# A change to a kernel

A Trainium2 kernel in Tile. Each change is traced through the code before it is run; then its result is given, and at the end why.

## The inputs

From the reference program:

~~~python
kernel_name = 'mk_seq_postln_d1_jaxref_r4_4c2e28'
~~~

The reference program's inputs, by name, type and shape:

~~~text
L0_attn_X: float32 [4, 2048, 256]
L0_attn_Wq: float32 [256, 256]
L0_attn_bq: float32 [256]
L0_attn_Wk: float32 [256, 256]
L0_attn_bk: float32 [256]
L0_attn_Wv: float32 [256, 256]
L0_attn_bv: float32 [256]
L0_ffn_router_w: float32 [256, 16]
L0_ffn_router_bias: float32 [16]
L0_ffn_expert_gate_w: float32 [15, 256, 128]
L0_ffn_expert_up_w: float32 [15, 256, 128]
L0_ffn_expert_down_w: float32 [15, 128, 256]
L0_ffn_conv_w: float32 [128, 256, 3]
L0_ffn_shared_up_w: float32 [256, 128]
L0_ffn_shared_down_w: float32 [128, 256]
~~~

## The kernel

This version passes the check below. Parts that the changes do not touch are left out, as marked.

~~~python
from contextlib import ExitStack
import concourse.bass as bass
import concourse.tile as tile
from concourse import mybir
from concourse.bass import ds
from concourse.masks import make_identity
from concourse._compat import with_exitstack
F32 = mybir.dt.float32
I32 = mybir.dt.int32
U32 = mybir.dt.uint32
AF = mybir.ActivationFunctionType
ALU = mybir.AluOpType
# ... lines 13 to 15 left out
P = 128
B, L, D = 4, 2048, 256
# ... lines 18 to 22 left out
E, NI = 16, 128
TB = 512
# ... lines 25 to 33 left out
    ident = pool.tile([P, P], F32, tag="ident", name="ident")
# ... lines 35 to 44 left out
        nc.vector.tensor_scalar(f, f, float(mul), None, op0=ALU.mult)
# ... lines 46 to 61 left out
    eps = pool.tile([P, 1], F32, tag="eps", name="eps")
# ... lines 63 to 71 left out
    def at_row(name, pairs, other=0.0):
# ... lines 73 to 89 left out
    turn = pool.tile([P, P], F32, tag="turn", name="turn")
    for a in range(2):
        half = slice(64 * a, 64 * a + 64)
# ... lines 93 to 111 left out
    c.update(ident=ident, j64=j64, base=base, modd=modd, meven=meven, iota=iota, eps=eps)
# ... lines 113 to 115 left out
    ident = c["ident"]
    with ExitStack() as st:
        wp = st.enter_context(tc.tile_pool(name="a_w", bufs=1))
        p2 = st.enter_context(tc.tile_pool(name="a_2", bufs=3))
# ... lines 120 to 138 left out
        for ch in range(NCHUNK):
# ... lines 140 to 143 left out
            xT = p2.tile([P, 2, TB], F32, tag="xT", name=f"xT{ch}")
# ... lines 145 to 179 left out
    ident, iota = c["ident"], c["iota"]
# ... lines 181 to 183 left out
        p2 = st.enter_context(tc.tile_pool(name="b_2", bufs=2))
# ... lines 185 to 192 left out
        for half in range(2):
# ... lines 194 to 225 left out
        norm = p1.tile([P, 32, NB], F32, tag="norm", name="norm")
        nc.vector.tensor_tensor(norm, low, bcast(rm, NB), op=ALU.subtract)
        lowe = p1.tile([P, 32, NB], F32, tag="lowe", name="lowe")
        nc.scalar.activation(lowe, norm, AF.Exp)
        nc.vector.tensor_tensor(norm, norm, rep(band, 32), op=ALU.add)
# ... lines 231 to 246 left out
        at = p1.tile([P, NSEL], U32, tag="at", name="at")
# ... lines 248 to 252 left out
        pos = p1.tile([P, NSEL], F32, tag="pos", name="pos")
# ... lines 254 to 288 left out
        nc.vector.tensor_copy(keep["rows"], codeT[:, 0:2, :, :])
# ... lines 290 to 310 left out
        nc.vector.tensor_tensor(norm, norm, bcast(thr2, NB), op=ALU.is_lt)
# ... lines 312 to 358 left out
        pg = st.enter_context(tc.tile_pool(name="c_g", bufs=3))
        p1 = st.enter_context(tc.tile_pool(name="c_1", bufs=1))
        p2 = st.enter_context(tc.tile_pool(name="c_2", bufs=2))
# ... lines 362 to 422 left out
            s["tiles"].append((sb, vt))
# ... lines 424 to 434 left out
            mt = p2.tile([P, 8, 33], F32, tag="mt", name=f"mt{g}")
# ... lines 436 to 440 left out
            sb, vt = s["tiles"][tp]
# ... lines 442 to 557 left out
        last = None
        for g in range(17):
            s = {"tiles": []}
# ... lines 561 to 585 left out
def prepare(tc, c, kf, x, weights, dram, nd, keep):
    nc = tc.nc
    ident = c["ident"]
    pe, dve, act, pool, sp = (
        InOrder(tc, e) for e in (nc.tensor, nc.vector, nc.scalar, nc.gpsimd, nc.sync)
    )
    with ExitStack() as st:
        wp = st.enter_context(tc.tile_pool(name="a_w", bufs=1))
        p1 = st.enter_context(tc.tile_pool(name="b_1", bufs=1))
        p2 = st.enter_context(tc.tile_pool(name="a_2", bufs=2))
        p4 = st.enter_context(tc.tile_pool(name="a_4", bufs=4))
# ... lines 597 to 599 left out
        pst = st.enter_context(tc.tile_pool(name="b_ps", bufs=1, space=PSUM))
# ... lines 601 to 607 left out
        for ch in range(3):
# ... lines 609 to 633 left out
        xT = wp.tile([P, 2, NT], F32, tag="xT", name="xT")
        xsum = wp.tile([P, 2, B * NB], F32, tag="xsum", name="xsum")
        def turn(ch):
            tok = slice(ch * TB, (ch + 1) * TB)
            xt = xts.pop(ch)
            for kc in range(2):
                pt = ps_t.tile([P, TB], F32, tag="pt", name=f"pt{ch}_{kc}")
                for j in range(4):
                    pe.transpose(
                        pt[:, j * P : (j + 1) * P], xt[:, j, kc * P : (kc + 1) * P], ident
                    )
                act.copy(xT[:, kc, tok], pt)
            dve.tensor_reduce(
                xsum[:, :, ch * 16 : ch * 16 + 16],
                xT[:, :, tok].rearrange("p k (n q) -> p k n q", q=BLK),
                axis=AX.X,
                op=ALU.add,
            )
# ... lines 652 to 694 left out
        for half in range(2):
# ... lines 696 to 710 left out
        norm = p1.tile([P, 32, NB], F32, tag="norm", name="norm")
# ... lines 712 to 825 left out
            at = p1.tile([P, R8], U32, tag="at", name="at")
# ... lines 827 to 832 left out
            pos = p1.tile([P, 2, R8], F32, tag="pos", name="pos")
# ... lines 834 to 950 left out
            dve.tensor_copy(keep["rows"][:, 0:2], coded[:, 0:2])
# ... lines 952 to 999 left out
        for ch in range(NCHUNK):
# ... lines 1001 to 1033 left out
def attend(tc, c, dram, keep, att, fills):
    nc = tc.nc
    ident = c["ident"]
    pe, dve, act, pool, sp = (
        InOrder(tc, e) for e in (nc.tensor, nc.vector, nc.scalar, nc.gpsimd, nc.sync)
    )
    def matmul(*args, **kw):
        return pe.matmul(*args, start=True, stop=True, **kw)
    rows_of = [dram[n].rearrange("n (h d) q -> (n h) (d q)", d=HD) for n in ("tabq", "tabk", "tabv")]
    NU = L // 256
    NX = L // P + 1
    NX0 = NX // 2 + 1
    GALL = 4 * B
    with ExitStack() as st:
        p1 = st.enter_context(tc.tile_pool(name="c_1", bufs=1))
        p2 = st.enter_context(tc.tile_pool(name="c_2", bufs=2))
        p3 = st.enter_context(tc.tile_pool(name="c_3", bufs=3))
        dp = st.enter_context(tc.tile_pool(name="c_d", bufs=1, space=DRAM))
        ps4 = st.enter_context(tc.tile_pool(name="c_p4", bufs=1, space=PSUM))
        ps2 = st.enter_context(tc.tile_pool(name="c_p2", bufs=1, space=PSUM))
        ps1 = st.enter_context(tc.tile_pool(name="c_p1", bufs=1, space=PSUM))
        NQ = 3
        KW = L + P
# ... lines 1057 to 1081 left out
        NO = 2
# ... lines 1083 to 1138 left out
            pa = ps4.tile([P, 4, 512], F32, tag="pa", name=f"pm{g}_{u}")
# ... lines 1140 to 1160 left out
            mt = p2.tile([32, P], F32, tag="mt", name=f"mt{g}_{h}")
# ... lines 1162 to 1169 left out
            pa = ps4.tile([P, 4, 512], F32, tag="pa", name=f"ps{g}_{u}")
# ... lines 1171 to 1219 left out
        tiles = {}
# ... lines 1221 to 1266 left out
                d["pa"] = ps2.tile([P, 2, 8, 2, 32], F32, tag="px", name=f"pS{k}")
# ... lines 1268 to 1446 left out
        def store_low(n):
            lv = keep["lw"].rearrange("p (c o b) x -> p b c o x", c=4, o=2)
# ... lines 1449 to 1455 stand in the diff
        def load_low(g, cc):
            b, i = g // 4, g % 4
            if cc == 0:
                groups[g]["lt"] = p1.tile([P, 16, 4, 18], F32, tag="lt", name=f"lt{g}")
            sp.dma_start(
# ... lines 1461 to 1519 left out
        TURN = 2 * NU
        plan = [[] for _ in range(TURN * (GALL + 3))]
        def put(slot, f, *args):
            plan[slot].append((f, args))
        OWN = {
            0: (0, 3, (6, 9, 10, 13)),
            1: (4, 7, (11, 14, 15, 18)),
# ... lines 1527 to 1560 stand in the diff
                put(z + scan, off_scan, g - 1)
                put(z + scan + 1, off_weights, g - 1)
                put(z + scale, off_scale, g - 1)
                put(z + at[0] - 2, off_hot, g - 1, 0)
                put(z + at[0] - 1, off_hot, g - 1, 1)
                for part in range(4):
# ... lines 1567 to 1586 stand in the diff
        for n in range(8):
            load(0, n)
        for k in range(NO):
# ... lines 1590 to 1602 left out
        for u in range(TURN // 2 * (GALL + 2)):
# ... lines 1604 to 1613 left out
            for f, args in plan[2 * u]:
                f(*args)
            if 0 <= us < NU * GALL:
                scores(us // NU, us % NU)
            if 0 <= uv < NU * GALL:
# ... lines 1619 to 1645 stand in the diff
    rw, rb, gw, uw, dw, cw, su, sd = w
    pe, dve, act, pool, sp = (
        InOrder(tc, e) for e in (nc.tensor, nc.vector, nc.scalar, nc.gpsimd, nc.sync)
    )
    with ExitStack() as st:
        wp = st.enter_context(tc.tile_pool(name="d_w", bufs=1))
        p1 = st.enter_context(tc.tile_pool(name="d_1", bufs=1))
        dp = st.enter_context(tc.tile_pool(name="d_d", bufs=1, space=DRAM))
        p2 = st.enter_context(tc.tile_pool(name="d_2", bufs=2))
# ... lines 1655 to 1661 stand in the diff
        ys = [dp.tile([TRASH[i], D], F32, tag=f"ys{i}", name=f"ys{i}") for i in range(NSEG)]
        accd = dp.tile([NT, D], F32, tag="accd", name="accd")
        dn = {}
        def load(ch):
            tok = ds(ch * TB, TB)
            d = dn[ch] = {}
            d["x"] = p3.tile([P, 4, D], F32, tag="xt", name=f"dx{ch}")
            sp.dma_start(out=d["x"], in_=x[tok, :].rearrange("(j p) f -> p j f", p=P))
            d["a"] = p3.tile([P, 4, D], F32, tag="at", name=f"da{ch}")
            sp.dma_start(out=d["a"], in_=att[tok, :].rearrange("(j p) f -> p j f", p=P))
        load(0)
        rwt = wp.tile([P, 2, E], F32, tag="rwt", name="rwt")
# ... lines 1674 to 1687 stand in the diff
        pool.affine_select(
            out=before, in_=before, pattern=[[1, P]], compare_op=ALU.is_gt, fill=0.0,
            base=0, channel_multiplier=-1,
        )
        trash = wp.tile([P, 2, max(SEGT)], F32, tag="trash", name="trash")
        pool.iota(
            trash, pattern=[[P, 2], [2 * P, max(SEGT)]], base=0, channel_multiplier=1,
            allow_small_or_imprecise_dtypes=True,
        )
        guw = wp.tile([P, NE, 2, 2 * NI], F32, tag="guw", name="guw")
        dwt = wp.tile([P, NE, D], F32, tag="dwt", name="dwt")
# ... lines 1699 to 1712 left out
            pm = ps_m.tile([P, TB], F32, tag="pm", name=f"pmc{k}")
# ... lines 1714 to 1720 left out
        segs = []
        seg_of = [i for i, n in enumerate(SEGS) for _ in range(n)]
        def begin(i):
            n = SEGT[i]
            def part(pl, tag, dt, k, *dims):
                size = k
                most = k * max(SEGT)
                for q in dims:
                    size, most = size * q, most * q
# ... lines 1730 to 1743 stand in the diff
            return segs[i], 4 * (ch - CH0[i])
        def add(ch):
            d = dn[ch]
            (pool if ch else dve).tensor_tensor(d["x"], d["x"], d["a"], op=ALU.add)
        def stats(z, name):
            s = p3.tile([P, 4, 6], F32, tag="ln_st", name=f"ln_st{name}")
            mv = p3.tile([P, 4, 2], F32, tag="ln_mv", name=f"ln_mv{name}")
            for j in range(4):
# ... lines 1752 to 1766 stand in the diff
            d["ln"] = stats(d["x"], f"a{ch}")
# ... lines 1768 to 1790 stand in the diff
            pm = ps_m.tile([P, TB], F32, tag="pm", name=f"pmr{ch}")
            for j in range(4):
                o = pm[:, j * E : j * E + E]
                for k in range(2):
                    pe.matmul(
# ... lines 1796 to 1803 stand in the diff
            dve.tensor_reduce(sc[:, 0, :], pr, axis=AX.X, op=ALU.max)
            dve.tensor_tensor(pr, pr, bcast(sc[:, 0, :], E), op=ALU.subtract)
            act.activation(pr, pr, AF.Exp)
            d["pr"], d["sc"] = pr, sc
        def gate(ch):
# ... lines 1809 to 1828 stand in the diff
            pr, sc = d["pr"], d["sc"]
            dve.tensor_reduce(sc[:, 1, :], pr, axis=AX.X, op=ALU.add)
            dve.reciprocal(sc[:, 1, :], sc[:, 1, :])
            dve.tensor_tensor(pr, pr, bcast(sc[:, 1, :], E), op=ALU.mult)
            m8 = p2.tile([P, 4, 8], F32, tag="m8", name=f"m8_{ch}")
            i8 = p2.tile([P, 4, 8], U32, tag="i8", name=f"i8_{ch}")
            for j in range(4):
# ... lines 1836 to 1842 stand in the diff
            m8, i8, sc = d["m8"], d["i8"], d["sc"]
            f2 = p2.tile([P, 4, 2], F32, tag="f2", name=f"f2_{ch}")
            dve.tensor_copy(f2, i8[:, :, 0:2])
            dve.tensor_tensor(sc[:, 2, :], m8[:, :, 0], m8[:, :, 1], op=ALU.add)
            dve.tensor_scalar(sc[:, 2, :], sc[:, 2, :], 1e-6, None, op0=ALU.add)
            dve.reciprocal(sc[:, 2, :], sc[:, 2, :])
            for i in range(2):
                o = s["hot"][:, i, :, j0 : j0 + 4]
                dve.tensor_tensor(
                    o, bcast(iota[:, 0:E], 4), rep(f2[:, :, i], E), op=ALU.is_equal
                )
                wt = s["w"][:, i, j0 : j0 + 4]
# ... lines 1855 to 1900 stand in the diff
            sm = p1.tile([P, 6, E], F32, tag="plsm", name=f"plsm{i}")
            si = p1.tile([P, E], I32, tag="plsi", name=f"plsi{i}")
            end, start, tiles, tend, adj = (sm[:, q, :] for q in range(5))
# ... lines 1904 to 1911 left out
            dve.tensor_tensor(adj, tend, tiles, op=ALU.subtract)
            dve.scalar_tensor_tensor(
                adj, adj, float(P), start, op0=ALU.mult, op1=ALU.subtract
            )
# ... lines 1916 to 1925 stand in the diff
                dve.tensor_reduce(
                    pf, hot.rearrange("p e t -> p t e"), axis=AX.X, op=ALU.add
                )
                dve.tensor_copy(s["pos"][:, k, :], pf)
# ... lines 1930 to 1938 left out
            dve.tensor_scalar(tf, tf, float(NE - 1), None, op0=ALU.min)
            dve.tensor_copy(s["of"][:, 0:mt], tf)
        def scatter(i, t):
# ... lines 1942 to 1950 stand in the diff
                tc.declare_no_dep(
                    d.ins, group=f"scatter{i}", reason="no two choices have the same row"
                )
# ... lines 1954 to 1965 stand in the diff
                    d.ins, sent.name,
                    mybir.DependencyInfo(
                        mybir.DependencyClass.Sync, mybir.DependencyReason.DATA
# ... lines 1969 to 2040 stand in the diff
                    out=y, out_offset=None, in_=ys[seg_of[ch]],
                    in_offset=bass.IndirectOffsetOnAxis(
                        ap=s["back"][:, k, j0 + j : j0 + j + 1], axis=0
# ... lines 2044 to 2046 left out
        def final_sum(ch, j):
            s, j0 = place_of(ch)
            acc, got = fn[ch]["acc"], fn[ch]["got"]
            for k in range(2):
                dve.scalar_tensor_tensor(
                    acc[:, j, :], got[2 * j + k], s["w"][:, k, j0 + j : j0 + j + 1],
                    acc[:, j, :], op0=ALU.mult, op1=ALU.add,
                )
        def final_stats(ch):
            fn[ch]["ln"] = stats(fn[ch]["acc"], f"b{ch}")
# ... lines 2057 to 2127 stand in the diff
    nc = tc.nc
    xf = x.flatten_outer_dims()
    of = out.flatten_outer_dims()
    cpool = ctx.enter_context(tc.tile_pool(name="const", bufs=1))
    dpool = ctx.enter_context(tc.tile_pool(name="dram", bufs=1, space=DRAM))
# ... lines 2133 to 2140 stand in the diff
    dram = {
        "qT": dpool.tile([D, NT], F32, tag="qT", name="qT"),
        "kT": dpool.tile([D, NT], F32, tag="kT", name="kT"),
        "tabq": dpool.tile([B * NB, D, BLK], F32, tag="tabq", name="tabq"),
        "tabk": dpool.tile([B * NB, D, BLK], F32, tag="tabk", name="tabk"),
        "tabv": dpool.tile([B * NB, D, BLK], F32, tag="tabv", name="tabv"),
        "v": dpool.tile([NT, H * 17], F32, tag="v", name="v"),
        "low": dpool.tile([B, 4, 4, NB // 4, 4, 18], F32, tag="low", name="low"),
        "list": dpool.tile([4, 16, NOFF], F32, tag="list", name="list"),
    }
    with tc.tile_pool(name="keepf", bufs=1) as kf:
        keep = {
            "rows": kf.tile([P, 3, OT, B], I32, tag="rows", name="rows"),
# ... lines 2154 to 2160 left out
        def fill(rows, n):
            return lambda eng: eng.dma_start(
                out=rows.rearrange("p n (k f) -> p (n k) f", f=64),
# ... lines 2164 to 2173 stand in the diff
            keep["flag"], min_val=0, max_val=1,
            skip_runtime_bounds_check_because="the result of a comparison",
# ... lines 2176 to 2178 left out
        with arms.Else():
            with ExitStack() as st:
# ... lines 2181 to 2197 left out
                with tc.tile_pool(name="sums", bufs=1) as sp:
# ... lines 2199 to 2213 left out
def kernel(**inputs):
# ... lines 2215 to 2220 left out
    arrays, args = {}, []
    for name in _INS:
        a = _np.ascontiguousarray(inputs[name])
        arrays[f"in_{name}_dram"] = a
        args.append(
            nc.dram_tensor(
# ... lines 2227 to 2236 left out
~~~

## The check

Each version is built for the chip and then run in the instruction-level simulator with its race detector on. The run must end, and the outputs must be finite and agree with the reference within bounds. A version can fail by a data race, a semaphore race, a deadlock, NaN or inf, wrong values, a read of memory that it has not written, or a refusal by the build. The simulator fills memory that was never written with NaN and refuses most reads of bytes that still belong to an earlier tile. Tile gives a tile its slot at its first write; tiles of one tag take their slots in the order in which the code first writes them, while other ready work may be reordered; a deadlock over slots is found when the kernel is built. The race detector takes semaphore waits and drains, with what follows from them, as order. Queue order serves between TensorE's matmuls and transposes, except in the row-tile case below; on another engine it does not order a compute instruction's write after an earlier compute instruction's read, whatever the distance. It also counts as data races, when nothing orders them, two engines on one PSUM bank and 32-partition quadrant, reads included; two matmuls from different row tiles of one tiling mode into one bank and quadrant; and two Pool instructions in which different Q7 cores both read or both write the same 16 partitions, the cores being counted from each operand's start partition. A wait on an engine's compute instruction covers its earlier compute instructions. Most reads of SBUF or PSUM bytes last written under another tensor's name are refused, padding included.

## Change 1, to the kernel above

~~~diff
--- before.py
+++ after.py
@@ -1449,7 +1449,7 @@
             for cc in range(4):
                 b, o, par = n // 4, n // 2 % 2, n % 2
                 dst = dram["low"][b, 2 * o + cc // 2, :, :, 2 * (cc % 2) + par, :]
-                sp.dma_start(
+                act.dma_start(
                     out=dst.rearrange("c w x -> w c x"),
                     in_=lv[par * 64 : par * 64 + 64, b, cc, o],
                 )
@@ -1527,34 +1527,41 @@
             2: (2, 5, (9, 12, 13, 16)),
             3: (0, 3, (7, 10, 11, 14)),
         }
-        for n in range(4 * B):
-            put(n, store_low, n)
-        for g in range(GALL + 2):
+        for g in range(0, GALL, 4):
             z, b, i = TURN * g, g // 4, g % 4
             if g < GALL and i == 0:
                 for t in range(OT):
                     k, at = b * OT + t, z + 7 * t
                     put(at, off_scores, k, 0)
-                    put(at, fetch, k + NO, 0)
+                    put(at + 2, fetch, k + NO, 0)
                     put(at + 1, off_v, k)
-                    put(at + 1, fetch, k + NO, 1)
+                    put(at + 3, fetch, k + NO, 1)
                     put(at + 1, off_scores, k, 1)
                     put(at + 2, off_exp, k)
-                    put(at + 2, fetch, k + NO, 2)
+                    put(at + 3, fetch, k + NO, 2)
                     put(at + 3, off_turn, k)
-                    put(at + 3, lay, k + NO, 0)
+                    put(at + 4, lay, k + NO, 0)
                     put(at + 4, off_values, k, 0)
-                    put(at + 4, lay, k + NO, 1)
+                    put(at + 5, lay, k + NO, 1)
                     put(at + 5, off_values, k, 1)
                     put(at + 5, take, k + NO, 0)
                     put(at + 6, off_store, k)
                     put(at + 6, take, k + NO, 1)
+        dense = {n for n, items in enumerate(plan) if any(f is off_scores for f, _ in items)}
+        def quiet(slot, f, *args):
+            while slot in dense:
+                slot += 1
+            put(slot, f, *args)
+        for n in range(4 * B):
+            put(n, store_low, n)
+        for g in range(GALL + 2):
+            z, b, i = TURN * g, g // 4, g % 4
             if g < GALL:
                 put(z + 11, lay_max, g, 0)
                 put(z + TURN + 2, lay_max, g, 1)
                 if g + 1 < GALL:
                     for n in range(8):
-                        put(z + n + 2, load, g + 1, n)
+                        quiet(z + n + 2, load, g + 1, n)
             if 0 < g <= GALL:
                 scan, scale, at = OWN[i]
                 put(z + scan, off_pen, g - 1)
@@ -1567,20 +1574,20 @@
                     put(z + at[part], off_sum, g - 1, part)
                 if g % 2 == 1:
                     for part in range(4):
-                        put(z + 2 + 2 * part, load_v, g - 1, 1, part)
+                        quiet(z + 2 + 2 * part, load_v, g - 1, 1, part)
             if g < GALL and g % 2 == 0:
                 for part in range(4):
-                    put(z + 11 + part, load_v, g, 0, part)
+                    quiet(z + 11 + part, load_v, g, 0, part)
             if g > 1:
                 put(z + 8, merge_exp, g - 2)
                 put(z + 9, merge_weights, g - 2)
                 put(z + 11, merge_band, g - 2)
-                put(z + 12, merge_end, g - 2)
+                quiet(z + 12, merge_end, g - 2)
             if 0 < g <= GALL:
                 for cc in range(4):
-                    put(z + 13 + cc, load_low, g - 1, cc)
+                    quiet(z + 13 + cc, load_low, g - 1, cc)
         for n, f in enumerate(fills):
-            put(TURN * GALL + 6 + n, f, sp)
+            put(TURN * GALL + 1 + n, f, sp)
         lists = {}
         begin(0)
         patterns(0)
@@ -1619,27 +1626,14 @@
                 values(uv // NU, uv % NU)
             for f, args in plan[2 * u + 1]:
                 f(*args)
-def normalise(nc, pool, eps, z, out, name):
-    st = pool.tile([P, 4, 6], F32, tag="ln_st", name=f"ln_st{name}")
-    mv = pool.tile([P, 4, 2], F32, tag="ln_mv", name=f"ln_mv{name}")
-    for j in range(4):
-        nc.vector.bn_stats(st[:, j, :], z[:, j, :])
-        nc.vector.bn_aggr(mv[:, j, :], st[:, j, :])
-    rs = pool.tile([P, 4], F32, tag="ln_rs", name=f"ln_rs{name}")
-    nc.scalar.activation(rs, mv[:, :, 1], AF.Sqrt, bias=eps)
-    nc.vector.reciprocal(rs, rs)
-    for j in range(4):
-        nc.vector.tensor_scalar(
-            out[:, j, :], z[:, j, :], mv[:, j, 0:1], rs[:, j : j + 1],
-            op0=ALU.subtract, op1=ALU.mult,
-        )
 NE = E - 1
-SEGS = (3, 4, 5, 4)
+SEGS = (3, 5, 5, 3)
 NSEG = len(SEGS)
 CH0 = [sum(SEGS[:i]) for i in range(NSEG)]
 SEGT = [n * TB // P for n in SEGS]
-MAXT = [(2 * n * TB + NE * (P - 1)) // P for n in SEGS]
+MAXT = [((2 * n * TB + NE * (P - 1)) // P + 1) // 2 * 2 for n in SEGS]
 TRASH = [n * P for n in MAXT]
+SORTED = [max(TRASH[i::2]) for i in range(2)]
 def experts(tc, c, x, att, w, xs, out):
     nc = tc.nc
     ident, iota, eps = c["ident"], c["iota"], c["eps"]
@@ -1655,7 +1649,8 @@
         p3 = st.enter_context(tc.tile_pool(name="d_3", bufs=3))
         p4 = st.enter_context(tc.tile_pool(name="d_4", bufs=4))
         px = st.enter_context(tc.tile_pool(name="d_x", bufs=2))
-        pg = st.enter_context(tc.tile_pool(name="d_g", bufs=6))
+        pr1 = st.enter_context(tc.tile_pool(name="d_r", bufs=9))
+        pg = st.enter_context(tc.tile_pool(name="d_g", bufs=8))
         ps_m = st.enter_context(tc.tile_pool(name="d_pm", bufs=2, space=PSUM))
         ps_h = st.enter_context(tc.tile_pool(name="d_ph", bufs=2, space=PSUM))
         ps_y = st.enter_context(tc.tile_pool(name="d_py", bufs=2, space=PSUM))
@@ -1674,14 +1669,16 @@
         act.dma_start(out=rwt, in_=rw.rearrange("(k p) e -> p k e", p=P))
         rbt = wp.tile([P, E], F32, tag="rbt", name="rbt")
         act.dma_start(out=rbt, in_=rb.unsqueeze(0).to_broadcast([P, E]))
-        cwn = wp.tile([P, D, 3], F32, tag="cwn", name="cwn")
+        cwn = p3.tile([P, 4 * D], F32, tag="facc", name="cwn")[:, 0 : 3 * D].rearrange(
+            "p (f t) -> p f t", t=3
+        )
         act.dma_start(out=cwn, in_=cw)
         sut = wp.tile([P, 2, NI], F32, tag="sut", name="sut")
         act.dma_start(out=sut, in_=su.rearrange("(k p) i -> p k i", p=P))
         sdt = wp.tile([P, D], F32, tag="sdt", name="sdt")
         act.dma_start(out=sdt, in_=sd)
         load(1)
-        ones = wp.tile([P, 512], F32, tag="ones", name="ones")
+        ones = wp.tile([P, E * max(SEGT)], F32, tag="ones", name="ones")
         dve.memset(ones, 1.0)
         before = wp.tile([P, P], F32, tag="before", name="before")
         pool.memset(before, 1.0)
@@ -1730,14 +1727,14 @@
                 t = pl.tile([P, most], dt, tag=tag, name=f"{tag}{i}")
                 return t[:, 0 : size * n]
             segs.append({
-                "x1": part(px, "x1", F32, 1, D).rearrange("p (t f) -> p t f", f=D),
+                "x1": {},
                 "hot": part(px, "hot", F32, 2, E).rearrange("p (k e t) -> p k e t", k=2, e=E),
                 "cnt": part(px, "cnt", F32, 1, E).rearrange("p (e t) -> p e t", e=E),
                 "w": part(p3, "w", F32, 2).rearrange("p (k t) -> p k t", k=2),
                 "pos": part(p3, "pos", I32, 2).rearrange("p (k t) -> p k t", k=2),
                 "back": part(p3, "back", I32, 2).rearrange("p (k t) -> p k t", k=2),
                 "sent": [],
-                "of": px.tile([1, max(MAXT)], I32, tag="of", name=f"of{i}"),
+                "of": p3.tile([1, max(MAXT)], I32, tag="of", name=f"of{i}"),
             })
         def place_of(ch):
             i = seg_of[ch]
@@ -1752,15 +1749,17 @@
                 dve.bn_stats(s[:, j, :], z[:, j, :])
             for j in range(4):
                 dve.bn_aggr(mv[:, j, :], s[:, j, :])
-            rs = p3.tile([P, 4], F32, tag="ln_rs", name=f"ln_rs{name}")
-            act.activation(rs, mv[:, :, 1], AF.Sqrt, bias=eps)
-            return mv, rs
-        def scale(z, o, mv, rs):
-            dve.reciprocal(rs, rs)
+            rs = p3.tile([P, 2, 4], F32, tag="ln_rs", name=f"ln_rs{name}")
+            dve.tensor_scalar(rs[:, 0], mv[:, :, 1], 1e-5, -0.5, op0=ALU.add, op1=ALU.pow)
+            dve.scalar_tensor_tensor(
+                rs[:, 1], mv[:, :, 0], -1.0, rs[:, 0], op0=ALU.mult, op1=ALU.mult
+            )
+            return rs
+        def scale(z, o, rs):
             for j in range(4):
-                dve.tensor_scalar(
-                    o[:, j, :], z[:, j, :], mv[:, j, 0:1], rs[:, j : j + 1],
-                    op0=ALU.subtract, op1=ALU.mult,
+                act.activation(
+                    o[:, j, :], z[:, j, :], AF.Identity,
+                    bias=rs[:, 1, j : j + 1], scale=rs[:, 0, j : j + 1],
                 )
         def norm_stats(ch):
             d = dn[ch]
@@ -1768,23 +1767,22 @@
         def norm(ch):
             s, j0 = place_of(ch)
             d = dn[ch]
-            d["x1"] = s["x1"][:, j0 : j0 + 4, :]
-            scale(d["x"], d["x1"], *d["ln"])
-        def turn_x(ch):
+            x1 = d["x1"] = pr1.tile([P, 4, D], F32, tag="x1", name=f"dx1_{ch}")
+            for j in range(4):
+                s["x1"][j0 + j] = x1[:, j, :]
+            scale(d["x"], x1, d["ln"])
+        def turn_x(ch, k):
             d = dn[ch]
-            xT = p3.tile([P, 2, TB + 2], F32, tag="xT", name=f"dxT{ch}")
-            if ch % (L // TB) == 0:
-                pool.memset(xT[:, :, 0:2], 0.0)
-            else:
-                pool.tensor_copy(xT[:, :, 0:2], dn[ch - 1]["xT"][:, :, TB : TB + 2])
-            d["xT"] = xT
-            for k in range(2):
-                pm = ps_m.tile([P, TB], F32, tag="pm", name=f"pmx{ch}_{k}")
-                for j in range(4):
-                    pe.transpose(
-                        pm[:, j * P : j * P + P], d["x1"][:, j, k * P : k * P + P], ident
-                    )
-                act.copy(xT[:, k, 2 : TB + 2], pm)
+            if k == 0:
+                xT = d["xT"] = p3.tile([P, 2, TB + 2], F32, tag="xT", name=f"dxT{ch}")
+                if ch % (L // TB) == 0:
+                    pool.memset(xT[:, :, 0:2], 0.0)
+                else:
+                    pool.tensor_copy(xT[:, :, 0:2], dn[ch - 1]["xT"][:, :, TB : TB + 2])
+            pm = ps_m.tile([P, TB], F32, tag="pm", name=f"pmx{ch}_{k}")
+            for j in range(4):
+                pe.transpose(pm[:, j * P : j * P + P], d["x1"][:, j, k * P : k * P + P], ident)
+            act.copy(d["xT"][:, k, 2 : TB + 2], pm)
         def logits(ch):
             d = dn[ch]
             xT = d["xT"]
@@ -1796,8 +1794,8 @@
                         o, lhsT=xT[:, k, 2 + j * P : 2 + j * P + P], rhs=rwt[:, k, :],
                         start=k == 0, stop=k == 1,
                     )
-            pr = p2.tile([P, 4, E], F32, tag="pr", name=f"pr{ch}")
-            sc = p2.tile([P, 6, 4], F32, tag="sc", name=f"sc{ch}")
+            pr = p3.tile([P, 4, E], F32, tag="pr", name=f"pr{ch}")
+            sc = p4.tile([P, 6, 4], F32, tag="sc", name=f"sc{ch}")
             dve.tensor_tensor(
                 pr, pm[:, 0 : 4 * E].rearrange("p (j e) -> p j e", e=E), rep(rbt, 4), op=ALU.add
             )
@@ -1809,20 +1807,23 @@
             d = dn[ch]
             xT = d["xT"]
             gp = ps_h.tile([P, TB], F32, tag="gp", name=f"gp{ch}")
-            up = ps_h.tile([P, TB], F32, tag="up", name=f"up{ch}")
             for i in range(6):
                 tap, k = i // 2, i % 2
                 pe.matmul(
                     gp, lhsT=cwt[:, k, tap, :], rhs=xT[:, k, tap : tap + TB],
                     start=i == 0, stop=i == 5,
                 )
+            d["h"] = p3.tile([P, TB], F32, tag="sg", name=f"sg{ch}")
+            act.activation(d["h"], gp, AF.Silu)
+        def up(ch):
+            d = dn[ch]
+            pu = ps_h.tile([P, TB], F32, tag="up", name=f"up{ch}")
             for k in range(2):
                 pe.matmul(
-                    up, lhsT=sut[:, k, :], rhs=xT[:, k, 2 : TB + 2], start=k == 0, stop=k == 1
-                )
-            sg = p2.tile([P, TB], F32, tag="sg", name=f"sg{ch}")
-            act.activation(sg, gp, AF.Silu)
-            d["h"], d["up"] = sg, up
+                    pu, lhsT=sut[:, k, :], rhs=d["xT"][:, k, 2 : TB + 2],
+                    start=k == 0, stop=k == 1,
+                )
+            dve.tensor_tensor(d["h"], d["h"], pu, op=ALU.mult)
         def route(ch):
             s, j0 = place_of(ch)
             d = dn[ch]
@@ -1836,7 +1837,6 @@
                 dve.max(out=m8[:, j, :], in_=pr[:, j, :])
                 dve.max_index(i8[:, j, :], m8[:, j, :], pr[:, j, :])
             d["m8"], d["i8"] = m8, i8
-            dve.tensor_tensor(d["h"], d["h"], d["up"], op=ALU.mult)
         def route_end(ch):
             s, j0 = place_of(ch)
             d = dn[ch]
@@ -1855,46 +1855,47 @@
                 dve.tensor_tensor(wt, m8[:, :, i], sc[:, 2, :], op=ALU.mult)
                 dve.tensor_tensor(sc[:, 3 + i, :], wt, o[:, NE, :], op=ALU.mult)
                 dve.tensor_tensor(wt, wt, sc[:, 3 + i, :], op=ALU.subtract)
-            dve.tensor_tensor(sc[:, 5, :], sc[:, 3, :], sc[:, 4, :], op=ALU.add)
+            dve.scalar_tensor_tensor(
+                sc[:, 5, :], sc[:, 3, :], 1.0, sc[:, 4, :], op0=ALU.add, op1=ALU.add
+            )
             dve.tensor_tensor(
                 s["cnt"][:, :, j0 : j0 + 4],
                 s["hot"][:, 0, :, j0 : j0 + 4],
                 s["hot"][:, 1, :, j0 : j0 + 4],
                 op=ALU.add,
             )
-        def residual(ch):
-            d = dn[ch]
-            x1, share = d["x1"], d["sc"][:, 5, :]
-            acc = d["acc"] = p3.tile([P, 4, D], F32, tag="acc", name=f"acc{ch}")
-            for j in range(4):
-                dve.scalar_tensor_tensor(
-                    acc[:, j, :], x1[:, j, :], share[:, j : j + 1], x1[:, j, :],
-                    op0=ALU.mult, op1=ALU.add,
-                )
         def down(ch, half):
             d = dn[ch]
-            h, acc = d["h"], d["acc"]
+            if half == 0:
+                d["acc"] = p2.tile([P, 4, D], F32, tag="acc", name=f"acc{ch}")
+            h, acc, x1, share = d["h"], d["acc"], d["x1"], d["sc"][:, 5, :]
             py = ps_y.tile([P, 2, D], F32, tag="py", name=f"py{ch}_{half}")
             for jj in range(2):
                 j = 2 * half + jj
                 pe.matmul(
-                    py[:, jj, :], lhsT=h[:, j * P : j * P + P], rhs=sdt,
-                    start=True, stop=True,
-                )
-            a2 = acc[:, 2 * half : 2 * half + 2, :]
-            dve.tensor_tensor(a2, a2, py, op=ALU.add)
+                    py[:, jj, :], lhsT=h[:, j * P : j * P + P], rhs=sdt, start=True, stop=True
+                )
+            for jj in range(2):
+                j = 2 * half + jj
+                dve.scalar_tensor_tensor(
+                    acc[:, j, :], x1[:, j, :], share[:, j : j + 1], py[:, jj, :],
+                    op0=ALU.mult, op1=ALU.add,
+                )
             if half == 1:
-                act.dma_start(
+                sp.dma_start(
                     out=accd[ds(ch * TB, TB), :].rearrange("(j p) f -> p j f", p=P), in_=acc
                 )
+        def count(i):
+            s, n = segs[i], E * SEGT[i]
+            cnt = s["cnt"].rearrange("p e t -> p (e t)")
+            pa = s["pa"] = ps_h.tile([P, TB], F32, tag="gp", name=f"pla{i}")
+            pe.matmul(pa[:, 0:n], lhsT=before, rhs=cnt, start=True, stop=True)
+            pb = s["pb"] = ps_h.tile([P, TB], F32, tag="up", name=f"plb{i}")
+            pe.matmul(pb[:, 0:n], lhsT=ones[:, 0:P], rhs=cnt, start=True, stop=True)
         def place(i):
-            s, nt, mt = segs[i], SEGT[i], MAXT[i]
+            s, nt = segs[i], SEGT[i]
             n = E * nt
-            cnt = s["cnt"].rearrange("p e t -> p (e t)")
-            pa = ps_m.tile([P, TB], F32, tag="pm", name=f"pla{i}")
-            pe.matmul(pa[:, 0:n], lhsT=before, rhs=cnt, start=True, stop=True)
-            pb = ps_m.tile([P, TB], F32, tag="pm", name=f"plb{i}")
-            pe.matmul(pb[:, 0:n], lhsT=ones[:, 0:P], rhs=cnt, start=True, stop=True)
+            pa, pb = s.pop("pa"), s.pop("pb")
             run2 = p1.tile([P, E * max(SEGT)], F32, tag="run", name=f"run{i}")[:, 0:n]
             run = run2.rearrange("p (e t) -> p e t", e=E)
             dve.tensor_tensor_scan(run2, ones[:, 0:n], pb[:, 0:n], 0.0, ALU.mult, ALU.add)
@@ -1916,10 +1917,14 @@
             dve.tensor_tensor(run2, run2, pb[:, 0:n], op=ALU.subtract)
             dve.tensor_tensor(run2, run2, pa[:, 0:n], op=ALU.add)
             dve.tensor_tensor(run, run, bcast(adj, nt), op=ALU.add)
+            s["place"] = run, tend
+        def place_end(i):
+            s, nt, mt = segs[i], SEGT[i], MAXT[i]
+            run, tend = s.pop("place")
             for k in range(2):
                 hot = s["hot"][:, k]
                 dve.tensor_scalar(
-                    run[:, NE, :], trash[:, k, 0:nt], float(TRASH[i]), None, op0=ALU.add
+                    run[:, NE, :], trash[:, k, 0:nt], float(SORTED[i % 2]), None, op0=ALU.add
                 )
                 dve.tensor_tensor(hot, hot, run, op=ALU.mult)
                 pf = p1.tile([P, max(SEGT)], F32, tag="pf", name=f"pf{i}_{k}")[:, 0:nt]
@@ -1942,9 +1947,9 @@
             s = segs[i]
             for k in range(2):
                 d = nc.gpsimd.indirect_dma_start(
-                    out=xs[i],
+                    out=xs[i % 2],
                     out_offset=bass.IndirectOffsetOnAxis(ap=s["pos"][:, k, t : t + 1], axis=0),
-                    in_=s["x1"][:, t, :],
+                    in_=s["x1"][t],
                     in_offset=None,
                 )
                 tc.keep_in_program_order(d)
@@ -1954,12 +1959,13 @@
                 tc.add_to_no_dep_group(f"scatter{i}", d.ins)
                 s["sent"].append(d.ins)
         PE = mybir.EngineType.PE
-        tiles = {}
-        def rows(i, t):
+        pairs = {}
+        def rows(i, q):
             assert len(segs[i]["sent"]) == 2 * SEGT[i]
-            xr = p4.tile([P, 2, D], F32, tag="xr", name=f"xr{i}_{t}")
+            xr = p3.tile([P, 2, D], F32, tag="xr", name=f"xr{i}_{q}")
             d = sp.dma_start(
-                out=xr, in_=xs[i][t * P : (t + 2) * P, :].rearrange("(j p) f -> p j f", p=P)
+                out=xr,
+                in_=xs[i % 2][2 * q * P : 2 * (q + 1) * P, :].rearrange("(j p) f -> p j f", p=P),
             )
             for sent in segs[i]["sent"]:
                 tc.add_manual_dep(
@@ -1969,72 +1975,76 @@
                     ),
                     reason="a tile's rows come from any of the scatters",
                 )
+            pairs[i, q] = {"x": xr}
+        def turn(i, q):
+            d = pairs[i, q]
+            pm = ps_m.tile([P, TB], F32, tag="pm", name=f"sT{i}_{q}")
             for j in range(2):
-                tiles[i, t + j] = {"x": xr[:, j, :]}
-        def turn(i, t):
-            d = tiles[i, t]
-            pm = ps_m.tile([P, TB], F32, tag="pm", name=f"sT{i}_{t}")
-            for k in range(2):
-                pe.transpose(pm[:, k * P : k * P + P], d["x"][:, k * P : k * P + P], ident)
-            xT = p4.tile([P, 2, P], F32, tag="sxT", name=f"sxT{i}_{t}")
-            act.copy(xT.rearrange("p k n -> p (k n)"), pm[:, 0 : 2 * P])
-            d["xT"] = xT
-        def inner(i, t):
-            d = tiles[i, t]
-            e = nc.values_load(
-                segs[i]["of"][0:1, t : t + 1], engines=[PE], min_val=0, max_val=NE - 1,
-                skip_runtime_bounds_check_because="clamped to the last expert, and a count",
-            )
-            d["e"] = e
-            gu = ps_h.tile([P, TB], F32, tag="gp" if t % 2 else "up", name=f"gu{i}_{t}")
-            for k in range(2):
+                for k in range(2):
+                    pe.transpose(
+                        pm[:, (2 * j + k) * P : (2 * j + k + 1) * P],
+                        d["x"][:, j, k * P : k * P + P], ident,
+                    )
+            xT = d["xT"] = p2.tile([P, 2, 2, P], F32, tag="sxT", name=f"sxT{i}_{q}")
+            act.copy(xT.rearrange("p j k n -> p (j k n)"), pm)
+        def inner(i, q, n):
+            d = pairs[i, q]
+            gu = ps_h.tile([P, 2, 2 * NI], F32, tag="gp" if n % 2 else "up", name=f"gu{i}_{q}")
+            d["e"] = []
+            for j in range(2):
+                t = 2 * q + j
+                e = nc.values_load(
+                    segs[i]["of"][0:1, t : t + 1], engines=[PE], min_val=0, max_val=NE - 1,
+                    skip_runtime_bounds_check_because="clamped to the last expert, and a count",
+                )
+                d["e"].append(e)
+                for k in range(2):
+                    pe.matmul(
+                        gu[:, j, :], lhsT=d["xT"][:, j, k, :],
+                        rhs=guw[:, ds(e, 1), k, :].rearrange("p o i -> p (o i)"),
+                        start=k == 0, stop=k == 1,
+                    )
+            sg = p2.tile([P, 2, NI], F32, tag="ssg", name=f"ssg{i}_{q}")
+            act.activation(sg, gu[:, :, 0:NI], AF.Silu)
+            d["sg"], d["gu"] = sg, gu
+        def inner_end(i, q):
+            d = pairs[i, q]
+            h = d["h"] = p2.tile([P, 2, NI], F32, tag="sh", name=f"sh{i}_{q}")
+            dve.tensor_tensor(h, d.pop("sg"), d.pop("gu")[:, :, NI : 2 * NI], op=ALU.mult)
+        def turn_h(i, q):
+            d = pairs[i, q]
+            pm = ps_m.tile([P, TB], F32, tag="pm", name=f"hT{i}_{q}")
+            for j in range(2):
+                pe.transpose(pm[:, j * P : j * P + P], d["h"][:, j, :], ident)
+            hT = d["hT"] = p2.tile([NI, 2, P], F32, tag="hT", name=f"shT{i}_{q}")
+            dve.tensor_copy(hT.rearrange("p j n -> p (j n)"), pm[:, 0 : 2 * P])
+        sent_back = {}
+        def outer(i, q):
+            d = pairs.pop((i, q))
+            py = ps_y.tile([P, 2, D], F32, tag="py", name=f"sy{i}_{q}")
+            for j in range(2):
                 pe.matmul(
-                    gu[:, 0 : 2 * NI], lhsT=d["xT"][:, k, :],
-                    rhs=guw[:, ds(e, 1), k, :].rearrange("p o i -> p (o i)"),
-                    start=k == 0, stop=k == 1,
-                )
-            sg = p3.tile([P, NI], F32, tag="ssg", name=f"ssg{i}_{t}")
-            act.activation(sg, gu[:, 0:NI], AF.Silu)
-            d["sg"], d["gu"] = sg, gu
-        def inner_end(i, t):
-            d = tiles[i, t]
-            h = p3.tile([P, NI], F32, tag="sh", name=f"sh{i}_{t}")
-            dve.tensor_tensor(h, d.pop("sg"), d.pop("gu")[:, NI : 2 * NI], op=ALU.mult)
-            d["h"] = h
-        def turn_h(i, t):
-            d = tiles[i, t]
-            pm = ps_m.tile([P, TB], F32, tag="pm", name=f"hT{i}_{t}")
-            pe.transpose(pm[:, 0:P], d["h"], ident)
-            hT = p3.tile([NI, P], F32, tag="hT", name=f"shT{i}_{t}")
-            dve.tensor_copy(hT, pm[:, 0:P])
-            d["hT"] = hT
-        both = {}
-        def outer(i, t):
-            d = tiles.pop((i, t))
-            py = ps_y.tile([P, 2, D], F32, tag="py", name=f"sy{i}_{t}")
-            pe.matmul(
-                py[:, 0, :], lhsT=d["hT"],
-                rhs=dwt[:, ds(d["e"], 1), :].rearrange("p o f -> p (o f)"),
-                start=True, stop=True,
-            )
-            if t % 2 == 0:
-                both[i] = p3.tile([P, 2, D], F32, tag="sy", name=f"ysb{i}_{t}")
-            act.copy(both[i][:, t % 2], py[:, 0, :])
-            if t % 2 == 1:
-                sp.dma_start(
-                    out=ys[i][(t - 1) * P : (t + 1) * P, :].rearrange("(j p) f -> p j f", p=P),
-                    in_=both[i],
-                )
+                    py[:, j, :], lhsT=d["hT"][:, j, :],
+                    rhs=dwt[:, ds(d["e"][j], 1), :].rearrange("p o f -> p (o f)"),
+                    start=True, stop=True,
+                )
+            both = p2.tile([P, 2, D], F32, tag="sy", name=f"ysb{i}_{q}")
+            act.copy(both, py)
+            sp.dma_start(
+                out=ys[i][2 * q * P : 2 * (q + 1) * P, :].rearrange("(j p) f -> p j f", p=P),
+                in_=both,
+            )
+            sent_back[i] = sent_back.get(i, 0) + 1
         fn = {}
         def final_load(ch):
             fn[ch] = {"got": []}
-            acc = fn[ch]["acc"] = p3.tile([P, 4, D], F32, tag="acc", name=f"facc{ch}")
+            acc = fn[ch]["acc"] = p3.tile([P, 4, D], F32, tag="facc", name=f"facc{ch}")
             sp.dma_start(
                 out=acc, in_=accd[ds(ch * TB, TB), :].rearrange("(j p) f -> p j f", p=P)
             )
         def final_gather(ch, j):
             s, j0 = place_of(ch)
-            assert (seg_of[ch], MAXT[seg_of[ch]] - 1) not in tiles and seg_of[ch] in both
+            assert sent_back[seg_of[ch]] == MAXT[seg_of[ch]] // 2
             for k in range(2):
                 y = pg.tile([P, D], F32, tag=f"y{k}", name=f"y{ch}_{j}_{k}")
                 pool.indirect_dma_start(
@@ -2057,71 +2067,75 @@
         def final_norm(ch):
             d = fn.pop(ch)
             ot = p3.tile([P, 4, D], F32, tag="at", name=f"dot{ch}")
-            scale(d["acc"], ot, *d["ln"])
+            scale(d["acc"], ot, d["ln"])
             act.dma_start(
                 out=out[ds(ch * TB, TB), :].rearrange("(j p) f -> p j f", p=P), in_=ot
             )
-        LEAD = 27
-        order = [(i, t) for i in range(NSEG) for t in range(MAXT[i])]
+        LEAD = 21
+        order = [(i, q) for i in range(NSEG) for q in range(MAXT[i] // 2)]
         end = LEAD + len(order)
-        DENSE = ((0, 4, 8), (12, 18, 28, 34), (66, 70, 74, 78, 82), (112, 117, 122, 127))
-        FINAL = (
-            (69, 76, 83), (115, 123, 143, 151), (169, 177, 185, 193, 201),
-            tuple(end + 4 + 4 * n for n in range(4)),
-        )
-        plan = {}
-        def put(slot, f, *args):
+        LEAD = 21
+        DENSE = ((1, 3, 5), (7, 9, 11, 13, 16), (21, 26, 31, 36, 41), (46, 51, 56))
+        FINAL = ((46, 51, 56), (76, 80, 84, 88, 92), (96, 99, 102, 105, 108), tuple(end + 2 + 2 * n for n in range(3)))
+        PACE = (3, 2, 2, 2)
+        early, late = {}, {}
+        def put(plan, slot, f, *args):
             plan.setdefault(max(slot, 0), []).append((f, args))
         for n in range(3):
-            put(5 + 3 * n, load_weights, 5 * n)
+            put(early, 3 + 4 * n, load_weights, 5 * n)
         for i in range(NSEG):
-            put(DENSE[i][0] - 5, begin, i)
+            put(early, DENSE[i][0] - 1, begin, i)
             for n, z in enumerate(DENSE[i]):
                 ch = CH0[i] + n
                 if ch > 1:
-                    put(z - 5, load, ch)
-                put(z - 1, add, ch)
-                put(z, norm_stats, ch)
-                put(z + 1, norm, ch)
-                put(z + 2, turn_x, ch)
-                put(z + 3, logits, ch)
-                put(z + 4, gate, ch)
-                put(z + 4, route, ch)
-                put(z + 5, route_end, ch)
-                put(z + 6, residual, ch)
-                put(z + 7, down, ch, 0)
-                put(z + 8, down, ch, 1)
+                    put(early, z - 5, load, ch)
+                put(early, z - 2 if ch > 3 else z - 1, add, ch)
+                put(early, z, norm_stats, ch)
+                put(late, z, norm, ch)
+                put(late, z + 1, turn_x, ch, 0)
+                put(late, z + 2, turn_x, ch, 1)
+                put(late, z + 3, logits, ch)
+                put(late, z + 4, gate, ch)
+                put(early, z + 5, route, ch)
+                put(early, z + 6, route_end, ch)
+                put(late, z + 5, up, ch)
+                put(late, z + 7, down, ch, 0)
+                put(late, z + 8, down, ch, 1)
             z = DENSE[i][-1] + 6
-            put(z, place, i)
+            put(late, z, count, i)
+            put(early, z + 1, place, i)
+            put(early, z + 2, place_end, i)
             for t in range(SEGT[i]):
-                put(z + 1 + t // 2, scatter, i, t)
+                put(early, z + 2 + t // PACE[i], scatter, i, t)
             for n, z in enumerate(FINAL[i]):
                 ch = CH0[i] + n
-                put(z, final_load, ch)
+                put(early, z, final_load, ch)
                 for j in range(4):
-                    put(z + j, final_gather, ch, j)
+                    put(early, z + (j if i == NSEG - 1 else j // 2), final_gather, ch, j)
                 for j in range(4):
-                    put(z + j + 5, final_sum, ch, j)
-                put(z + 9, final_stats, ch)
-                put(z + 10, final_norm, ch)
-        for slot in range(max(max(plan), end + 5) + 1):
+                    put(early, z + 3 + j, final_sum, ch, j)
+                put(early, z + 7, final_stats, ch)
+                put(late, z + 7, final_norm, ch)
+        def pair(n):
+            return order[n] if 0 <= n < len(order) else None
+        for slot in range(max(max(early), max(late), end + 3) + 1):
             n = slot - LEAD
-            def tile_at(k):
-                return order[k] if 0 <= k < len(order) else None
-            if tile_at(n + 6) and (n + 6) % 2 == 0:
-                rows(*tile_at(n + 6))
-            if tile_at(n - 4):
-                outer(*tile_at(n - 4))
-            if tile_at(n):
-                inner(*tile_at(n))
-            for f, args in plan.get(slot, ()):
+            if pair(n + 3):
+                rows(*pair(n + 3))
+            for f, args in early.get(slot, ()):
                 f(*args)
-            if tile_at(n):
-                inner_end(*tile_at(n))
-            if tile_at(n + 2):
-                turn(*tile_at(n + 2))
-            if tile_at(n - 2):
-                turn_h(*tile_at(n - 2))
+            if pair(n):
+                inner(*pair(n), n)
+            if pair(n + 1):
+                turn(*pair(n + 1))
+            if pair(n - 2):
+                outer(*pair(n - 2))
+            if pair(n):
+                inner_end(*pair(n))
+            for f, args in late.get(slot, ()):
+                f(*args)
+            if pair(n - 1):
+                turn_h(*pair(n - 1))
 @with_exitstack
 def kernel_body(ctx: ExitStack, tc, x, wq, bq, wk, bk, wv, bv, *rest):
     *moe, out = rest
@@ -2133,8 +2147,8 @@
     c = constants(nc, cpool)
     att = dpool.tile([NT, D], F32, tag="att", name="att")
     xs = [
-        dpool.tile([TRASH[i] + 2 * P * SEGT[i], D], F32, tag=f"xs{i}", name=f"xs{i}")
-        for i in range(NSEG)
+        dpool.tile([SORTED[i] + 2 * P * max(SEGT[i::2]), D], F32, tag=f"xs{i}", name=f"xs{i}")
+        for i in range(2)
     ]
     nd = dpool.tile([B * H, NB * NB], F32, tag="nd", name="nd")
     weights = ((wq, bq), (wk, bk), (wv, bv))
@@ -2164,10 +2178,10 @@
                 in_=zero.to_broadcast([P, n * (D // 64), 64]),
             )
         fills = []
-        for i in range(NSEG):
-            rows = xs[i][0 : TRASH[i], :].rearrange("(p n) f -> p n f", p=P)
-            for t0 in range(0, MAXT[i], 10):
-                n = min(10, MAXT[i] - t0)
+        for i in range(2):
+            rows = xs[i][0 : SORTED[i], :].rearrange("(p n) f -> p n f", p=P)
+            for t0 in range(0, SORTED[i] // P, 5):
+                n = min(5, SORTED[i] // P - t0)
                 fills.append(fill(rows[:, t0 : t0 + n], n))
         prepare(tc, c, kf, xf, weights, dram, nd, keep)
         flag = nc.values_load(
~~~

### Trace

1. The diff, hunk by hunk.
   - `store_low` issues from `act`.
   - The attention plan moves `fetch`, `lay` and some loads, adds `quiet`, and starts the fills at slot `TURN * GALL + 1`.
   - `normalise` goes. `SEGS` becomes (3,5,5,3), `MAXT` is made even, and `SORTED` is new.
   - Pools: `d_r` (9) is new and `d_g` has 8. `cwn` moves into tag `facc`, and `ones` shrinks.
   - `begin`: `x1` becomes a dict and `of` moves to `p3`.
   - `stats`/`scale`: `pow` on DVE and Identity on ACT replace Sqrt and reciprocal.
   - `norm`, `turn_x`, `logits`, `gate`/`up`, `route`, `down`: new tiles and splits; `residual` goes.
   - `count`, `place`, `place_end`: the PSUM counts move to tags `gp`/`up`.
   - `scatter`/`rows` use `xs[i % 2]`, and tiles are handled in pairs.
   - `DENSE`, `FINAL`, `LEAD` and the slot loop are new.
   - `xs` shrinks to two tensors, and the fills follow.

2. Sizes. With `TB // P = 4`, `SEGT` = 12, 20, 20, 12. For three chunks (3072+1905)//128 = 38; for five (5120+1905)//128 = 54. `MAXT` = 38, 54, 54, 38, already even. `SORTED` = [6912, 6912]. Each `xs` has 6912 + 256·20 = 12032 rows. The largest trash row is 6912 + 128 + 256·19 + 127 = 12031, in bounds.

3. Fills. `range(0, 54, 5)` gives 11 per tensor, 22 in all, at slots 257 to 278. The loop has u < 144, so slots reach 287 and every fill runs. Both sorted regions are covered.

4. Attention plan. Dense slots come as pairs z+7t, z+7t+1, so `quiet` shifts by at most two. `load(g+1, 7)` wants z+9 and lands at z+11 at the latest, before z+16. Could `load_low` allocate `lt` (one buffer) before `merge_end` releases it? The shift is monotone, and `merge_end` is put first on a tie, so the order holds. The last `store_low` is slot 15 and the first `load_low` slot 29. The deadlines of `load_v` lie in omitted `values` lines, so nothing is concluded there.

5. Is `xs` reused too early? The pairs are 19, 27, 27, 19, so 92 in all and `end` = 113. `rows` runs at slot = index + 18: segment 0 at 18 to 36, segment 1 at 37 to 63, segment 2 at 64 to 90, segment 3 at 91 to 109. Scatters: segment 0 at 13 to 16, segment 1 at 24 to 33, segment 2 at 49 to 58, segment 3 at 64 to 69. Segment 2 follows the reads of segment 0 (36 < 49), and segment 3 those of segment 1 (63 < 64). The no-dependency group is per segment, so ordering against older reads stays tracked. This closes.

6. PSUM. `d_pm` 2, `gp` 2, `up` 2 and `py` 2 fill eight banks. `count` writes n = 16·20 = 320 columns, below the 512 fp32 that the Trainium skill's PSUM page allows per bank. `count(0)` is late slot 11 and `place(0)` early slot 12. `gate(3)` comes after `count(0)` in slot 11 and takes the other `gp` buffer. `gu`, with two halves of 256, is one bank; its groups run one after the other on disjoint columns, so the second start loses nothing.

7. `x1` with 9 buffers. Chunk 9 is written at slot 26 and chunk 0 was scattered by 14. Chunk 12 is written at 41, chunk 3 scattered at 24 to 25. Chunk 15 is written at 56, chunk 6 scattered at 30 to 31. All earlier in code order, with `down` earlier too.

8. `cwn` in `facc`: 3·256 of 1024 floats. Three buffers hold `cwn`, `facc0` and `facc1`; `facc2`, at slot 56, takes the slot of `cwn`, whose use is in the setup. `xT` with 3: `turn_x(3)` is slot 8 and `up(0)` late slot 6; `turn_x(6)` is 14 and `up(3)` 12. Both close.

9. The per-segment tiles in `px` have two buffers. `hot` of segment 2 is first written at 21+6 = 27; `place_end(0)` read `hot` of segment 0 at slot 13. `hot` of segment 3 is written at 52, after `place_end(1)` at 24. Closed.

10. The per-segment tiles in `p3` have three buffers for four segments: `"w": part(p3, "w", F32, 2)`. The tile of segment 3 needs the slot of segment 0. Its first write is in `route_end(13)`, `dve.tensor_tensor(wt, m8[:, :, i], ...)`. Chunk 13 has z = 46, so this is early slot 52.
   - The last reader of segment 0's `w` is `final_sum(2, j)`, through `s["w"][:, k, j0 + j : j0 + j + 1]`. `FINAL[0]` = (46, 51, 56), so chunk 0 sums at 49 to 52, chunk 1 at 54 to 57, and chunk 2 at 59 to 62.
   - So does the write at slot 52 come before reads that must finish before it may take the slot? Yes: `final_sum(1)` and `final_sum(2)` are all later.

11. Can the scheduler escape by moving the sums ahead? Both functions issue on `dve`, built as `InOrder(tc, e)`, one wrapper for the engine's stream. Its body is omitted, but its name and use mean program order on that engine. `route_end(13)` waits for the release of `w0`; the release waits for `final_sum(2, 3)`; that stands behind `route_end(13)` on DVE. This is a cycle.

12. Compared with the passing schedule: segment 3 began with `DENSE` 112, so its `w` was written at 117, while the last sum of segment 0 was 83 + 3 + 5 = 91. There the release came first; the new tables reverse this.

13. Siblings. `back` of segment 3 is written at `place_end(3)`, slot 64, while `final_gather(2)` ends at 57. `pos` of segment 0 is last read at 16. `of` of segment 0 is last read by `inner` at 21 + 18 = 39, before 64. Only `w` fails.

14. Remaining checks. `pow` with -0.5 replaces Sqrt and reciprocal, with the printed 1e-5. The residual becomes x1·(1+share) + py, the same algebra, with one PSUM tensor input per instruction. The Trainium skill's ScalarE page allows per-partition scale and bias operands, as the new Identity calls use.

15. Weighing. No race or stale read was found in the printed lines. The cycle over tag `w` does not depend on run-time values, and a slot deadlock is found while the kernel is built, before the simulator runs. What remains uncertain is the unseen body of `InOrder`. The forecast is a deadlock over the segment weights' slot.

Verdict before the run: it deadlocks (chance of passing: 8 in 100).

### Result

The version deadlocked.

~~~text
DeadlockException: Deadlock detected!
Tile w3_45917 (needed by I-46488, InstTensorTensor from kernel.py::585) is waiting for a slot of tag 'w' of pool 'd_3' (bufs=3); all of that tag's slots are held by w0_43467, w1_43612, w2_44383.
If the tiles on a line above must be live at the same time, raise bufs= for their tag or give some of them another tag.
  line 2247, in kernel: with _tile.TileContext(nc) as tc:
~~~

## Trying a fix

Steps 10 and 11 already found this fault. In the message, w3_45917 is the tag `w` tile of segment 3, and w0_43467, w1_43612 and w2_44383 hold all three slots of `d_3`. A repair can supply a fourth slot; `d_4` has four buffers.

~~~diff
--- before.py
+++ after.py
@@ -1731,5 +1731,5 @@
                 "hot": part(px, "hot", F32, 2, E).rearrange("p (k e t) -> p k e t", k=2, e=E),
                 "cnt": part(px, "cnt", F32, 1, E).rearrange("p (e t) -> p e t", e=E),
-                "w": part(p3, "w", F32, 2).rearrange("p (k t) -> p k t", k=2),
+                "w": part(p4, "w", F32, 2).rearrange("p (k t) -> p k t", k=2),
                 "pos": part(p3, "pos", I32, 2).rearrange("p (k t) -> p k t", k=2),
                 "back": part(p3, "back", I32, 2).rearrange("p (k t) -> p k t", k=2),
~~~

Four segments now have four slots of `w`, so `route_end(13)` at slot 52 waits for no `final_sum`. The net cost is one buffer of 2·20·4 = 160 bytes per partition. A recount of `facc`, `at`, `y0`, `y1`, `x1`, `back` and the PSUM tags finds each earlier use placed before the reuse. A fault hidden behind the deadlock, such as a race in the moved attention loads, remains the main risk. Chance of passing: 77 in 100.

The patched version was refused by the build.

~~~text
DOES NOT COMPILE: (TensorScalarPtr: I-43487)Source Kernel "kernel:"File "kernel.py",line 585 [INTERNAL_ERROR] [NCC_IXCG864] ISA check failed
 6# 0x0000564849CC359B in bin/walrus_driver
[cut]
~~~

### A second try, on top of the first

The slot deadlock is gone, and a build refusal that it hid shows. The message, cut at its end, names a TensorScalarPtr, I-43487, and a failed ISA check. Counting tiles and instructions from w0_43467 gives `pos`, `back`, `of` up to 43470, `add(0)` 43471, `load(2)` up to 43475, then in `norm_stats(0)` two tiles, four `bn_stats`, four `bn_aggr` up to 43485, and `rs` 43486. So I-43487 is the change's `tensor_scalar` with `op1=ALU.pow`; no other printed line uses `pow`. The message does not say which field fails, so `pow` is the likely one. A repair has to supply the same 1/sqrt without it. `AF.Sqrt` with `bias=eps` and `dve.reciprocal`, the replaced forms, built before. The negated product and the Identity scaling stay.

~~~diff
--- before.py
+++ after.py
@@ -1751,5 +1751,6 @@
                 dve.bn_aggr(mv[:, j, :], s[:, j, :])
             rs = p3.tile([P, 2, 4], F32, tag="ln_rs", name=f"ln_rs{name}")
-            dve.tensor_scalar(rs[:, 0], mv[:, :, 1], 1e-5, -0.5, op0=ALU.add, op1=ALU.pow)
+            act.activation(rs[:, 0], mv[:, :, 1], AF.Sqrt, bias=eps)
+            dve.reciprocal(rs[:, 0], rs[:, 0])
             dve.scalar_tensor_tensor(
                 rs[:, 1], mv[:, :, 0], -1.0, rs[:, 0], op0=ALU.mult, op1=ALU.mult
~~~

Both replacement instructions are of kinds that the passing version built, and `eps` is still unpacked in `experts`. The round trip from DVE to ACT and back follows code order on both queues, so it adds no cycle, and `rs` keeps its size. Further refusals could still stand behind this one, with the `scalar_tensor_tensor` lines and Identity operands the nearest, and the simulator has not yet run on the new schedule, whose attention part rests on omitted lines. Chance of passing: 77 in 100.

The patched version passed the check.

The run confirms the fourth `w` buffer and that the build accepts `Sqrt` with `reciprocal` where it refused the `pow` instruction; which field it refused stays open. The patched version was not run on a chip. The patch cures both faults. It gives up the change's root on DVE alone, so ACT and DVE alternate again in `stats`, and 160 bytes per partition. Later `DENSE` or earlier `FINAL` entries could also cure the first fault, untested.

## Why change 1 failed

The deciding rule for the deadlock is that a tile beyond its tag's buffers waits for the release of an older one; the message reports that wait, and the order comes from the code. Before the change three buffers served, because the last reads of segment 0's weights came well before segment 3's first write.

The second fault has its own rule: an instruction that Tile can order must still pass the back end's ISA check, which comes later in the build, so the deadlock hid the refusal. The refused instruction is, by the count of the second try, the `tensor_scalar` in `stats` with `op0=ALU.add` and `op1=ALU.pow`. `Sqrt` on ACT, followed by `reciprocal` on DVE, computed this before the change, and the build accepted both. That the build accepted everything else once this line was replaced bears the count out; it does not show that `pow` alone, in another form, would be refused.

On a chip. The build stops while the instructions are being ordered, so no program exists and nothing reaches a chip.

The trace in hindsight. The forecast was right. Steps 10 and 11 decided it and hold. Step 11 rested on the omitted body of `InOrder`; the deadlock bears its reading out. Step 4's "the first `load_low` slot 29" rests on the left-out value of `OT`: above 4, slots 28 and 29 are dense and it lands at 30, with the same conclusion. The `load_v` deadlines, open there, met no objection in the patched version. Step 14 weighed `pow` for its algebra and not for whether the build accepts the instruction; with the deadlock removed, the build refused it.

To carry over. When a schedule is tightened so that late work of one segment overlaps early work of a later one, compare, for each per-segment tag with fewer buffers than segments, the place in the code of the new first write with that of the last use of the tile whose buffer it needs. It deadlocks when that last use stands behind the write, on the same in-order engine or through waits over other engines. A deadlock ends the build early, so check separately that each new instruction form is one the build accepts.
